# Respacing of the MLP input transposes over conv steps 6 and 7, with a new Act/Vector work split in the first hidden block

A Trainium2 kernel in raw Bass, reviewed for correctness before it was run.

## The reference

~~~python
import numpy as np
import jax
import jax.numpy as jnp
def _softmax(x, axis=-1):
    return jax.nn.softmax(x, axis=axis)
def _gelu(x):
    return jax.nn.gelu(x, approximate=True)
def _silu(x):
    return jax.nn.silu(x)
def _sigmoid(x):
    return jax.nn.sigmoid(x)
def _layernorm(x, axis=-1, eps=1e-05):
    m = jnp.mean(x, axis=axis, keepdims=True)
    v = jnp.var(x, axis=axis, keepdims=True)
    return (x - m) / jnp.sqrt(v + eps)
def _scatter_add(tgt, idx, src, axis=0):
    return tgt.at[idx].add(src)
def _segment_sum(src, seg, n):
    return jax.ops.segment_sum(src, seg, n)
kernel_name = 'mk_conv_preact_d4_conv_nchw8_r4_8d78a8'
def setup_inputs(seed: int=0):
    np.random.seed(seed)
    _w = jnp.asarray
    def _rec_inputs():
        import jax
        import jax.numpy as jnp
        _gk = jax.random.key(seed)
        x = -0.0001546 + 1 * jax.random.normal(jax.random.fold_in(_gk, 1), (4, 8, 256, 256), jnp.float32)
        return x
    x = _rec_inputs()
    def _L0_conv_setup():
        import jax, jax.numpy as jnp
        import numpy as np
        key = jax.random.key(seed)
        k1, k2, k3 = jax.random.split(key, 3)
        x = jax.random.normal(k1, (16, 8, 256, 256), dtype=jnp.float32)
        weight = jax.random.normal(k2, (8, 8, 3, 3), dtype=jnp.float32) * 0.1
        bias = jax.random.normal(k3, (8,), dtype=jnp.float32) * 0.1
        return {'x': x, 'weight': weight, 'bias': bias}
    _L0_conv_all = _L0_conv_setup()
    _L0_conv_in = {k: v for k, v in _L0_conv_all.items() if k in ('weight', 'bias')}
    del _L0_conv_all
    def _L1_conv_setup():
        import jax, jax.numpy as jnp
        import numpy as np
        key = jax.random.key(seed)
        k1, k2, k3 = jax.random.split(key, 3)
        x = jax.random.normal(k1, (16, 8, 256, 256), dtype=jnp.float32)
        weight = jax.random.normal(k2, (8, 8, 3, 3), dtype=jnp.float32) * 0.1
        bias = jax.random.normal(k3, (8,), dtype=jnp.float32) * 0.1
        return {'x': x, 'weight': weight, 'bias': bias}
    _L1_conv_all = _L1_conv_setup()
    _L1_conv_in = {k: v for k, v in _L1_conv_all.items() if k in ('weight', 'bias')}
    del _L1_conv_all
    def _L2_conv_setup():
        import jax, jax.numpy as jnp
        import numpy as np
        B, E, N, D, F = (2, 8, 256, 256, 1024)
        key = jax.random.key(seed)
        k_x, k_w1, k_w2 = jax.random.split(key, 3)
        x = jax.random.normal(k_x, (B, E, N, D), dtype=jnp.float32)
        w1 = jax.random.normal(k_w1, (E, D, F), dtype=jnp.float32) * (1.0 / np.sqrt(D))
        b1 = jnp.zeros((E, F), dtype=jnp.float32)
        w2 = jax.random.normal(k_w2, (E, F, D), dtype=jnp.float32) * (1.0 / np.sqrt(F))
        b2 = jnp.zeros((E, D), dtype=jnp.float32)
        return {'x': x, 'w1': w1, 'b1': b1, 'w2': w2, 'b2': b2}
    _L2_conv_all = _L2_conv_setup()
    _L2_conv_in = {k: v for k, v in _L2_conv_all.items() if k in ('w1', 'b1', 'w2', 'b2')}
    del _L2_conv_all
    def _L3_conv_setup():
        import jax, jax.numpy as jnp
        import numpy as np
        key = jax.random.key(seed)
        k1, k2, k3 = jax.random.split(key, 3)
        x = jax.random.normal(k1, (16, 8, 256, 256), dtype=jnp.float32)
        weight = jax.random.normal(k2, (8, 8, 3, 3), dtype=jnp.float32) * 0.1
        bias = jax.random.normal(k3, (8,), dtype=jnp.float32) * 0.1
        return {'x': x, 'weight': weight, 'bias': bias}
    _L3_conv_all = _L3_conv_setup()
    _L3_conv_in = {k: v for k, v in _L3_conv_all.items() if k in ('weight', 'bias')}
    del _L3_conv_all
    return {'x': x, 'L0_conv_weight': _L0_conv_in['weight'], 'L0_conv_bias': _L0_conv_in['bias'], 'L1_conv_weight': _L1_conv_in['weight'], 'L1_conv_bias': _L1_conv_in['bias'], 'L2_conv_w1': _L2_conv_in['w1'], 'L2_conv_b1': _L2_conv_in['b1'], 'L2_conv_w2': _L2_conv_in['w2'], 'L2_conv_b2': _L2_conv_in['b2'], 'L3_conv_weight': _L3_conv_in['weight'], 'L3_conv_bias': _L3_conv_in['bias']}
def reference(x, L0_conv_weight, L0_conv_bias, L1_conv_weight, L1_conv_bias, L2_conv_w1, L2_conv_b1, L2_conv_w2, L2_conv_b2, L3_conv_weight, L3_conv_bias):
    import jax
    import jax.numpy as jnp
    def _L0_conv_ref(x, weight, bias):
        import jax, jax.numpy as jnp
        import numpy as np
        out = jax.lax.conv_general_dilated(x, weight, window_strides=(1, 1), padding=((1, 1), (1, 1)), dimension_numbers=('NCHW', 'OIHW', 'NCHW'))
        return out + bias[None, :, None, None]
    def _L1_conv_ref(x, weight, bias):
        import jax, jax.numpy as jnp
        import numpy as np
        out = jax.lax.conv_general_dilated(x, weight, window_strides=(1, 1), padding=((1, 1), (1, 1)), dimension_numbers=('NCHW', 'OIHW', 'NCHW'))
        return out + bias[None, :, None, None]
    def _L2_conv_ref(x, w1, b1, w2, b2):
        import jax, jax.numpy as jnp
        import numpy as np
        B, E, N, D, F = (2, 8, 256, 256, 1024)
        h = jnp.einsum('bend,edf->benf', x, w1) + b1[None, :, None, :]
        h = jax.nn.gelu(h, approximate=False)
        out = jnp.einsum('benf,efd->bend', h, w2) + b2[None, :, None, :]
        return out
    def _L3_conv_ref(x, weight, bias):
        import jax, jax.numpy as jnp
        import numpy as np
        out = jax.lax.conv_general_dilated(x, weight, window_strides=(1, 1), padding=((1, 1), (1, 1)), dimension_numbers=('NCHW', 'OIHW', 'NCHW'))
        return out + bias[None, :, None, None]
    def _gn(v, G=4, eps=1e-05):
        B_, C_, H_, W_ = v.shape
        g = v.reshape(B_, G, C_ // G, H_, W_)
        m = jnp.mean(g, axis=(2, 3, 4), keepdims=True)
        s = jnp.var(g, axis=(2, 3, 4), keepdims=True)
        return ((g - m) / jnp.sqrt(s + eps)).reshape(v.shape)
    def _ln_c(v, eps=1e-06):
        m = jnp.mean(v, axis=1, keepdims=True)
        s = jnp.var(v, axis=1, keepdims=True)
        return (v - m) / jnp.sqrt(s + eps)
    def _ln_t(v, eps=1e-05):
        m = jnp.mean(v, axis=-1, keepdims=True)
        s = jnp.var(v, axis=-1, keepdims=True)
        return (v - m) / jnp.sqrt(s + eps)
    def _to_tokens(v):
        B_, C_, H_, W_ = v.shape
        return v.reshape(B_, C_, H_ * W_).transpose(0, 2, 1)
    def _from_tokens(t, like):
        B_, C_, H_, W_ = like.shape
        return t.transpose(0, 2, 1).reshape(B_, C_, H_, W_)
    x = x + _L0_conv_ref(_gn(x), L0_conv_weight, L0_conv_bias)
    x = x + _L1_conv_ref(_gn(x), L1_conv_weight, L1_conv_bias)
    x = x + _L2_conv_ref(_gn(x), L2_conv_w1, L2_conv_b1, L2_conv_w2, L2_conv_b2)
    x = x + _L3_conv_ref(_gn(x), L3_conv_weight, L3_conv_bias)
    return x
_drawn_inputs = setup_inputs
def setup_inputs(seed=0):
    import zlib
    import numpy as np
    out = dict(_drawn_inputs(seed))
    spreads = {'L2_conv_b1': (0.0, 0.284), 'L2_conv_b2': (0.0, 0.1)}
    factors = {}
    for name, (base, spread) in spreads.items():
        noise = np.random.default_rng([zlib.crc32(name.encode()), seed]).standard_normal(out[name].shape)
        drawn = base * np.exp(spread * noise) if base else spread * noise
        out[name] = jnp.asarray(drawn.astype(out[name].dtype))
    for name, factor in factors.items():
        out[name] = (out[name] * factor).astype(out[name].dtype)
    return out
~~~

## The kernel before

This version passed the check below.

Parts that the change does not touch are left out, as marked.

~~~python
from contextlib import ExitStack
import concourse.bass as bass
from concourse import mybir
ALU = mybir.AluOpType
ACT = mybir.ActivationFunctionType
F32 = mybir.dt.float32
F16 = mybir.dt.float16
U32 = mybir.dt.uint32
ds = bass.ds
P = 128
NB, NC, NH, NW = 4, 8, 256, 256
R = 8
W2 = 2
HALF_P = NC * R
NT = NH // R
NJ = NW // W2
IMG = NT * NJ
CH = 512
NCH = IMG // CH
TC = CH // NJ
NPR = NCH // 2
QUAD = 4
NQ = NCH // QUAD
PITCH = NJ + 2
GROUP = 2 * R * W2
EPS = 1e-5
NE, NF = 8, 1024
LAST = NE - 2
ENDING = ((LAST, 0, LAST), (LAST + 1, 0, LAST + 1), (LAST, 1, LAST + 2), (LAST + 1, 1, LAST + 3))
FT = NF // P
DH = W2
NPAIR = NB // 2
TT = 2 * NT
XS, WS, HS = 64.0, 256.0, 16.0
HK = 48
KH = HK + 1
ABOVE, BELOW, THIRD, DEAL = 0, 1, 2, 3
SIDE, EDGE, CWN = P, P + HALF_P, P + 2 * HALF_P
RING = 5
G_RING = 4
G2_BANK, TR_BANK, STAT_BANK = 4, 6, 5
L3_BANKS = (1, 2, 3, 0, 4)
WARM_UP = 8
WARM_TILES = 14
THIRDS_BY_ACT = ((0, 0), (11, 0), (11, 1),)
RSTD_STEPS = 3
HALO_HALF = 128
X0_CUTS = (0, 3, 5, 7, 8)
PRODUCTS = ((0, 0), (1, 0), (0, 1))
def pieces(g):
    if g == 0:
        return [(0, 1), (1, 1), (2, 2), (4, 1), (5, 1), (6, 2)]
    return [(0, 2), (2, 2), (4, 1), (5, 1), (6, 2)]
PIECES = [(g, i, n) for g in range(12) for i, n in pieces(g)]
PIECE_OF = {(g, i + k): m for m, (g, i, n) in enumerate(PIECES) for k in range(n)}
FIRST_PIECE = {g: PIECE_OF[g, 0] for g in range(12)}
ORDER = [("c", g, i) for g in range(8) for i in range(NCH)]
ORDER += [("y", b, i) for b in range(3) for i in range(NCH)]
ORDER += [("c", 8, i) for i in range(QUAD)] + [("y", 3, 0), ("y", 3, 1)]
ORDER += [("c", 8, i) for i in range(QUAD, NCH)] + [("y", 3, i) for i in range(2, NCH)]
ORDER += [("c", g, i) for g in range(9, 12) for i in range(NCH)]
X_NEW_AT = {k: n + 1 for n, k in enumerate(ORDER)}
PREPARED = {(6, 0, 1): (0, 1), (6, QUAD, 0): (2, 3), (6, QUAD, 1): (4, 5),
            (7, 0, 0): (6, 7), (7, 0, 1): (8, 9), (7, QUAD, 0): (10, 11),
            (7, QUAD, 1): (12, 13, 14, 15)}
def stat_of_step(g):
    return g if g < 8 else g + 4
def image_of_step(g):
    return g % 4
SLOTS = 3
SLOT = [g % SLOTS for g in range(8)] + [g % SLOTS for g in range(4)]
HAD = [max((f for f in range(g) if SLOT[f] == SLOT[g]), default=None) for g in range(12)]
USES = [SLOT[:g].count(SLOT[g]) for g in range(12)]
def bass_program(nc, x, consts, ones, cw, w1, w2, out):
    ctx = ExitStack()
    def at(name, offset, shape, dt):
        return nc.alloc_sbuf_tensor_at(name, shape, dt, offset=offset)
    def sem(name):
        return nc.alloc_semaphore(name)
    base = (nc.sbuf_base + 31) // 32 * 32
    X_OFF = base
    XY_OFF = X_OFF + NB * IMG * 4
    XN_OFF = XY_OFF + NB * IMG * 4
    XN_SLOT = 2 * NT * PITCH * 2
    HALO_OFF = XN_OFF + 2 * XN_SLOT
    CW_OFF = HALO_OFF + 2 * XN_SLOT
    SCR_OFF = CW_OFF + 3 * 2 * CWN * 2
    C_OFF = SCR_OFF + 2 * 2 * CH * 4
    X = at("X", X_OFF, [P, NB * IMG], F32)
    XT = at("XT", XY_OFF, [P, NPAIR, TT, DH, NC, 2, R], F16)
    YT = at("YT", XY_OFF, [P, NPAIR, TT, DH, NC, R], F32)
    XN = [at(f"XN{s}", XN_OFF + s * XN_SLOT, [P, 2, NT, PITCH], F16) for s in range(2)]
    HALO = [at(f"HALO{s}", HALO_OFF + s * XN_SLOT, [P, 2, NT, PITCH], F16) for s in range(2)]
    THIRD_OFF = XY_OFF + 3 * IMG * 4 - 2 * XN_SLOT
    XN.append(at("XN2", THIRD_OFF, [P, 2, NT, PITCH], F16))
    HALO.append(at("HALO2", THIRD_OFF + XN_SLOT, [P, 2, NT, PITCH], F16))
    HID = [at(f"HID{p}", XN_OFF + p * XN_SLOT, [P, 2, FT, CH], F16) for p in range(NPAIR)]
    W1F = at("W1F", HALO_OFF, [P, DH * NF], F32)
    W1S = at("W1S", HALO_OFF + DH * NF * 4, [P, 2, DH * NF], F16)
    W2F = at("W2F", HALO_OFF + XN_SLOT, [P, FT * NW], F32)
    W2S = at("W2S", HALO_OFF + XN_SLOT + FT * NW * 4, [P, 2, FT * NW], F16)
    PRE = at("PRE", XY_OFF + 3 * IMG * 4, [P, NCH, CH], F32)
    PRE3 = at("PRE3", XN_OFF + XN_SLOT, [P, NCH, CH], F32)
    CWF = at("CWF", XY_OFF, [P, 3, CWN], F32)
    CWT = at("CWT", CW_OFF, [P, 2, 3, CWN], F16)
    SCR = at("SCR", SCR_OFF, [P, 2, 2 * CH], F32)
    o = C_OFF
    CONST = at("CONST", o, [P, 2 * P + (FT + DH) * NE], F32); o += (2 * P + (FT + DH) * NE) * 4
    ST = at("ST", o, [P, 4, NCH, 6], F32); o += 4 * NCH * 6 * 4
    MV = at("MV", o, [P, 16, 2], F32); o += 16 * 2 * 4
    SM = at("SM", o, [P, 16, 5], F32); o += 16 * 5 * 4
    SC = at("SC", o, [P, 16, 2], F32); o += 16 * 2 * 4
    RS = at("RS", o, [P, 8], F32); o += 32
    assert o <= nc.sbuf_usable_end, (o, nc.sbuf_usable_end)
    IDF, GRP, BT = CONST[:, 0:P], CONST[:, P:2 * P], CONST[:, 2 * P:]
    HALF = RS[:, 2:3]
    PS = nc.alloc_psum_tensor("PS", [P, 8 * CH], F32)
    def bank(k, p0=0, p1=P):
        if isinstance(k, int):
            return PS[p0:p1, k * CH:(k + 1) * CH]
        return PS[p0:p1, ds(k * CH, CH)]
    def conv_bank(q):
        return q % RING if q < 8 * NCH else L3_BANKS[(q - 8 * NCH) % RING]
    def stat_psum(n, col):
        k = 0 if n == 13 else STAT_BANK
        return PS[:, k * CH + col:k * CH + col + 1]
    def pre(m):
        return PRE[:, m % NCH] if m < 3 * NCH else PRE3[:, m % NCH]
    def xt_part(m, part):
        b, j = m // NCH, m % NCH
# ... lines 131 to 138 left out
    def x_chunk(b, i, n=1):
        return X[:, b * IMG + i * CH:b * IMG + (i + n) * CH]
    x0_in = [sem(f"x0_in{k}") for k in range(4)]
    x1_in = [sem(f"x1_in{k}") for k in range(2)]
# ... lines 143 to 174 left out
    g1_mm = sem("g1_mm")
    gelu_ok = sem("gelu_ok")
    hid_hi, hid_ok = sem("hid_hi"), sem("hid_ok")
    g2_mm = sem("g2_mm")
    yt_ok = sem("yt_ok")
# ... lines 180 to 204 left out
    def _(sp):
# ... lines 206 to 214 left out
        def halos(g):
            s = SLOT[g]
            if HAD[g] is not None:
                sp.wait_ge(conv_mm, 2 * NCH * (HAD[g] + 1))
            sp.wait_ge(pads_ok[s], 1 if g < 8 else 2)
            sp.wait_ge(zero_ok[s], 2 if g < 8 else 4)
            sp.wait_ge(lo_ok, PIECE_OF[g, QUAD] + 1)
            halo_columns(sp, s, 0, NT // 2, halo_a[s])
            if (g, 0) not in THIRDS_BY_ACT:
# ... lines 224 to 232 left out
        def load_w1(e):
            if e > 0:
                sp.wait_ge(w1_ok, e)
            sp.dma_start(W1F[:], w1[e if e < NE else e - 2]).then_inc(w1_in, 16)
        def load_w2(e):
            if e > 0:
                sp.wait_ge(w2_ok, e)
            sp.dma_start(W2F[:], w2[e if e < NE else e - 2]).then_inc(w2_in, 16)
        for g in range(8):
            halos(g)
# ... lines 243 to 259 left out
    def _(pool):
# ... lines 261 to 267 left out
        def scale_and_bias(n):
# ... lines 269 to 271 left out
            pool.wait_ge(rstd_ok, RSTD_STEPS * n + 1)
            pool.tensor_scalar(t, r0, r0, SM[:, n, 4:5], ALU.mult, ALU.mult).then_inc(rstd_ok, 1)
            pool.wait_ge(rstd_ok, RSTD_STEPS * n + 2)
            pool.tensor_scalar(SC[:, n, 0:1], t, 1.5 * XS, r0, ALU.add, ALU.mult
                               ).then_inc(rstd_ok, 1)
            pool.wait_ge(rstd_ok, RSTD_STEPS * n + 3)
            pool.tensor_tensor(SC[:, n, 1:2], SM[:, n, 3:4], SC[:, n, 0:1], ALU.mult
                               ).then_inc(norm_ok, 1)
        def low_part(m):
# ... lines 281 to 285 left out
            pool.tensor_tensor(XN[s][:, 1, rows, 1:NJ + 1],
                               SCR[:, m % 2, 0:n * CH].rearrange("p (t j) -> p t j", j=NJ),
                               XN[s][:, 0, rows, 1:NJ + 1], ALU.subtract).then_inc(lo_ok, 1)
        def low_parts(g, first=0, last=None):
            for k in range(len(pieces(g)))[first:last]:
                low_part(FIRST_PIECE[g] + k)
        def pre_chunk(m):
# ... lines 293 to 298 left out
            pool.tensor_scalar(pre(m), x_chunk(b, j), SC[:, 8 + b, 0:1], SC[:, 8 + b, 1:2],
                               ALU.mult, ALU.add).then_inc(pre_ok, 1)
        pool.memset(HALF, -0.5).then_inc(half_ok, 1)
        pool.wait_ge(half_ok, 1)
# ... lines 303 to 306 left out
        pool.wait_ge(cw_whole, 1)
        pool.tensor_tensor(CWT[:, 1].rearrange("p l k -> p (l k)"), SCR[:, 0, 0:3 * CWN],
                           CWT[:, 0].rearrange("p l k -> p (l k)"), ALU.subtract
                           ).then_inc(cw_ok, 1)
# ... lines 311 to 345 left out
    def _(act):
# ... lines 347 to 354 left out
        def normalise_piece(m):
# ... lines 356 to 358 left out
            act.activation(XN[s][:, 0, i * TC:(i + n) * TC, 1:NJ + 1],
                           src.rearrange("p (t j) -> p t j", j=NJ), ACT.Identity,
                           bias=SC[:, k, 1:2], scale=SC[:, k, 0:1]).then_inc(hi_ok, 1)
            if m >= 2:
                act.wait_ge(lo_ok, m - 1)
            act.activation(SCR[:, m % 2, 0:n * CH], src, ACT.Identity,
                           bias=SC[:, k, 1:2], scale=SC[:, k, 0:1]).then_inc(xn_ok, 1)
        def slot_free(g):
            act.wait_ge(norm_ok, stat_of_step(g) + 1)
            if HAD[g] is not None:
                s, f = SLOT[g], HAD[g]
                act.wait_ge(conv_mm, 2 * NCH * (f + 1))
                act.wait_ge(halo_a[s], HALO_HALF * USES[g])
                act.wait_ge(halo_b[s], HALO_HALF * USES[g])
            if g == 8:
                act.wait_ge(hid_ok, NE * NPAIR * FT)
            if g in (8, 9):
                act.wait_ge(g2_mm, 4 * (NE - 1) + 2 * (g - 7))
            if g == 10:
                act.wait_ge(ty_mm, 3 * NCH)
        def normalise(g):
            slot_free(g)
            for k in range(len(pieces(g))):
                normalise_piece(FIRST_PIECE[g] + k)
        def xt_high(m):
            act.wait_ge(pre_mm, m + 1)
            act.copy(xt_part(m, 0), tr_bank(m)).then_inc(xt_hi, 1)
        def split_high(src, dst, landed, made, e):
            act.wait_ge(landed, 16 * e + 16)
            act.activation(dst[:, 0], src[:], ACT.Copy, scale=WS).then_inc(made, 1)
        def gelu(e, ft, a):
            act.wait_ge(g1_mm, a + 1)
            act.activation(SCR[:, ft % 2, 0:CH], bank(ft % G_RING), ACT.Gelu,
                           bias=BT[:, ds(e * FT + ft, 1)], scale=1.0 / (XS * WS)
                           ).then_inc(gelu_ok, 1)
        def first_hidden():
            for ft in range(FT):
                if ft == 0:
                    act.wait_ge(lo_ok, FIRST_PIECE[8])
                elif ft >= 2:
                    act.wait_ge(hid_ok, ft - 1)
                gelu(0, ft, ft)
                xt_high(2 * NCH + ft)
                if ft == 3:
                    split_high(W2F, W2S, w2_in, w2_hi, 0)
        def hidden(e, p):
            for ft in range(FT):
                act.wait_ge(hid_ok, e * 16 + p * FT + (ft - 1))
                gelu(e, ft, e * 16 + p * FT + ft)
        def next_w1(e):
            act.wait_ge(g1_mm, e * 16)
            split_high(W1F, W1S, w1_in, w1_hi, e)
        def result(e, p, dh):
            act.wait_ge(g2_mm, e * 4 + (p * DH + dh + 1))
            act.activation(
                yt_part(e, p, dh),
                bank(G2_BANK + dh).rearrange("p (t r) -> p t r", r=R),
                ACT.Identity, bias=BT[:, ds(e * DH + (NE * FT + dh), 1)],
                scale=1.0 / (HS * WS)).then_inc(yt_ok, 1)
        def results(e):
            for p in range(NPAIR):
                for dh in range(DH):
                    result(e, p, dh)
        act.wait_ge(cw_in, 16)
        act.activation(CWT[:, 0], CWF[:], ACT.Copy, scale=WS).then_inc(cw_hi, 1)
        act.activation(SCR[:, 0, 0:3 * CWN], CWF[:].rearrange("p l k -> p (l k)"), ACT.Copy,
                       scale=WS).then_inc(cw_whole, 1)
        act.wait_ge(cst_in, 16)
        act.wait_ge(cw_ok, 1)
        slot_free(0)
        for k in range(5):
            normalise_piece(k)
        act.wait_ge(lo_ok, PIECE_OF[0, QUAD] + 1)
        halo_thirds(act, 0, 0, NT // 2, halo_a[0])
        normalise_piece(5)
        for g in range(1, 8):
            normalise(g)
        for m in range(2 * NCH):
            xt_high(m)
            if m == NCH + 1:
# ... lines 439 to 458 left out
        def ending_hidden(k):
# ... lines 460 to 462 left out
            for ft in range(FT):
# ... lines 464 to 466 left out
                if p == 1:
                    act.wait_ge(gelu_ok, a + 1)
                    act.activation(HID[k % 2][:, 0, ft], SCR[:, ft % 2, 0:CH], ACT.Copy, scale=HS
                                   ).then_inc(hid_hi, 1)
            if k + 1 < len(ENDING):
                act.wait_ge(g1_mm, 16 * LAST + FT * (k + 1))
                split_high(W1F, W1S, w1_in, w1_hi, load + 1)
        def ending_result(k, dh):
            e, p, _ = ENDING[k]
            act.wait_ge(g2_mm, 4 * LAST + 2 * k + dh + 1)
            act.activation(
                yt_part(e, p, dh),
                bank(G2_BANK + dh).rearrange("p (t r) -> p t r", r=R),
                ACT.Identity, bias=BT[:, e * DH + NE * FT + dh:e * DH + NE * FT + dh + 1],
                scale=1.0 / (HS * WS)).then_inc(yt_ok, 1)
        for k in range(len(ENDING) - 1):
            ending_hidden(k)
# ... lines 484 to 494 left out
        def store(b):
            for i in range(0, NCH, 2):
                act.wait_ge(x_new, X_NEW_AT["c", 8 + b, i + 1])
                act.dma_start(out[b][:, i * CH:(i + 2) * CH], x_chunk(b, i, 2)
                              ).then_inc(out_done, 16)
        def last_thirds(half):
# ... lines 501 to 503 left out
            act.wait_ge(conv_mm, 2 * NCH * (HAD[11] + 1))
            act.wait_ge(lo_ok, PIECE_OF[11, NCH - 1 if half else QUAD] + 1)
            halo_thirds(act, s, half * NT // 2, (half + 1) * NT // 2, (halo_a, halo_b)[half][s])
        for g in range(9, 11):
# ... lines 508 to 518 left out
    def _(dve):
# ... lines 520 to 523 left out
        def aggregate(n):
            dve.wait_ge(bn_ok, bn_count[0])
            dve.bn_aggr(MV[:, n], ST[:, n % 4].rearrange("p c s -> p (c s)")
                        ).then_inc(mv_ok, 1)
        def deviation(n):
            dve.wait_ge(mean_mm, n + 1)
            mean = stat_psum(n, 0)
            dve.tensor_tensor(SM[:, n, 0:1], MV[:, n, 0:1], mean, ALU.subtract
                              ).then_inc(dev_ok, 1)
            dve.tensor_scalar(SM[:, n, 3:4], mean, -1.0, None, ALU.mult).then_inc(dev_ok, 1)
            dve.wait_ge(dev_ok, 2 * n + 2)
            dve.scalar_tensor_tensor(out=SM[:, n, 1:2], in0=SM[:, n, 0:1],
                                     scalar=SM[:, n, 0:1], in1=MV[:, n, 1:2],
                                     op0=ALU.mult, op1=ALU.add).then_inc(spread_ok, 1)
        def variance(n):
            dve.wait_ge(var_mm, n + 1)
            dve.tensor_scalar(SM[:, n, 2:3], stat_psum(n, 1), EPS, None, ALU.add
                              ).then_inc(var_ok, 1)
            dve.tensor_scalar(SM[:, n, 4:5], stat_psum(n, 1), EPS, -0.5 * XS, ALU.add, ALU.mult
                              ).then_inc(var_ok, 1)
        def input_stats(b, i):
# ... lines 545 to 547 left out
            elif b == 1:
                dve.wait_ge(x1_in[i // 4], 16)
            else:
                dve.wait_ge(x2_in if b == 2 else x3_in, 16)
            stats_chunk(b, x_chunk(b, i), i)
        def conv_update(g, i):
            q, xc = NCH * g + i, x_chunk(image_of_step(g), i)
            dve.wait_ge(conv_mm, 4 * (q // 2 + 1))
            dve.scalar_tensor_tensor(out=xc, in0=bank(conv_bank(q)), scalar=1.0 / (XS * WS),
                                     in1=xc, op0=ALU.mult, op1=ALU.add).then_inc(x_new, 1)
        def conv_stats(g, i):
            dve.wait_ge(x_new, X_NEW_AT["c", g, i])
            stats_chunk(4 + g, x_chunk(image_of_step(g), i), i)
        def xt_low(m):
            dve.wait_ge(xt_hi, m + 1)
            dve.tensor_tensor(xt_part(m, 1), tr_bank(m), xt_part(m, 0), ALU.subtract
                              ).then_inc(xt_lo, 1)
        def mlp_chunk(b, i):
            m = NCH * b + i
            xc = x_chunk(b, i)
            dve.wait_ge(ty_mm, m + 1)
            dve.tensor_tensor(xc, bank(TR_BANK + m % 2), xc, ALU.add).then_inc(x_new, 1)
            dve.wait_ge(x_new, X_NEW_AT["y", b, i])
            stats_chunk(12 + b, xc, i)
        def split_low(src, dst, landed, high, made, e):
            dve.wait_ge(landed, 16 * e + 16)
            dve.wait_ge(high, e + 1)
            dve.scalar_tensor_tensor(out=dst[:, 1], in0=src[:], scalar=WS, in1=dst[:, 0],
                                     op0=ALU.mult, op1=ALU.subtract).then_inc(made, 1)
        for i in range(NCH):
            input_stats(0, i)
        aggregate(0)
        deviation(0)
        variance(0)
        for i in range(NCH):
            input_stats(1, i)
        aggregate(1)
        for n in (1, 2):
            for i in range(NCH):
                input_stats(n + 1, i)
                if i == 0:
                    deviation(n)
                if i == 2:
                    variance(n)
            aggregate(n + 1)
        for g in range(8):
            for i in range(0, NCH, QUAD):
                for m in PREPARED.get((g, i, 0), ()):
                    xt_low(m)
                for k in range(QUAD):
                    conv_update(g, i + k)
                if i > 0:
                    variance(3 + g)
                for m in PREPARED.get((g, i, 1), ()):
                    xt_low(m)
                for k in range(QUAD):
                    conv_stats(g, i + k)
                if i == 0:
                    deviation(3 + g)
                if (g, i) == (7, 0):
                    split_low(W1F, W1S, w1_in, w1_hi, w1_ok, 0)
            aggregate(4 + g)
        def hidden(e, p, extra=None, first=False):
            if not first:
                dve.wait_ge(g2_mm, e * 4 + (2 * p - 2))
            for ft in range(FT):
                a = e * 16 + (p * FT + ft)
                dve.wait_ge(gelu_ok, a + 1)
                dve.tensor_scalar(HID[p][:, 0, ft], SCR[:, ft % 2, 0:CH], HS, None, ALU.mult
                                  ).then_inc(hid_hi, 1)
                dve.wait_ge(hid_hi, a + 1)
                dve.scalar_tensor_tensor(out=HID[p][:, 1, ft], in0=SCR[:, ft % 2, 0:CH],
                                         scalar=HS, in1=HID[p][:, 0, ft], op0=ALU.mult,
                                         op1=ALU.subtract).then_inc(hid_ok, 1)
                if extra is not None:
                    extra(ft)
        def next_w1(e):
            split_low(W1F, W1S, w1_in, w1_hi, w1_ok, e)
        def w2_parts(e):
            split_low(W2F, W2S, w2_in, w2_hi, w2_ok, e)
        def in_first(ft):
            xt_low(2 * NCH + ft)
            if ft == 3:
                deviation(11)
            if ft == 5:
                variance(11)
                w2_parts(0)
        hidden(0, 0, in_first, first=True)
        for j in range(NCH):
            xt_low(3 * NCH + j)
        dve.wait_ge(pre_mm, NB * NCH)
        hidden(0, 1, first=True)
        next_w1(1)
        with dve.Fori(1, LAST) as e:
            w2_parts(e)
            for p in range(NPAIR):
                hidden(e, p)
            next_w1(e + 1)
        def ending_hidden(k, extra=None):
            e, p, load = ENDING[k]
            dve.wait_ge(g2_mm, 4 * LAST + 2 * k - 2)
            for ft in range(FT):
                a = 16 * LAST + FT * k + ft
                if p == 0:
                    dve.wait_ge(gelu_ok, a + 1)
                    dve.tensor_scalar(HID[k % 2][:, 0, ft], SCR[:, ft % 2, 0:CH], HS, None,
                                      ALU.mult).then_inc(hid_hi, 1)
                dve.wait_ge(hid_hi, a + 1)
                dve.scalar_tensor_tensor(out=HID[k % 2][:, 1, ft], in0=SCR[:, ft % 2, 0:CH],
                                         scalar=HS, in1=HID[k % 2][:, 0, ft], op0=ALU.mult,
                                         op1=ALU.subtract).then_inc(hid_ok, 1)
                if extra is not None:
                    extra(ft)
            if k + 1 < len(ENDING):
                next_w1(load + 1)
        def in_third(ft):
            if ft in (4, 7):
                mlp_chunk(0, (4, 7).index(ft))
        def in_fourth(ft):
            if ft == 2:
                mlp_chunk(1, 2)
                variance(12)
            if ft in (4, 6):
                mlp_chunk(1, ft // 2 + 1)
        w2_parts(LAST)
        ending_hidden(0)
        w2_parts(LAST + 1)
        ending_hidden(1)
        w2_parts(LAST + 2)
        ending_hidden(2, in_third)
        for i in range(2, NCH):
# ... lines 679 to 681 left out
        mlp_chunk(1, 1)
        deviation(12)
        w2_parts(LAST + 3)
        ending_hidden(3, in_fourth)
        for i in range(5, NCH):
            mlp_chunk(1, i)
        aggregate(13)
        deviation(13)
        variance(13)
        for i in range(NCH):
            mlp_chunk(2, i)
        aggregate(14)
        def last_updates(g, i, n):
            for k in range(QUAD):
                conv_update(g, i + k)
                if n is not None and k == 0:
                    deviation(n)
                if n is not None and k == 1:
                    variance(n)
        last_updates(8, 0, 14)
        mlp_chunk(3, 0)
        mlp_chunk(3, 1)
        last_updates(8, QUAD, None)
        for i in range(2, NCH):
            mlp_chunk(3, i)
        aggregate(15)
        for g in range(9, 12):
            for i in range(0, NCH, QUAD):
                last_updates(g, i, 15 if (g, i) == (9, 0) else None)
    @block.tensor
    def _(pe):
        def group_mean(n):
# ... lines 714 to 716 left out
            elif n == 13:
                pe.wait_ge(gelu_ok, NE * NPAIR * FT)
            elif n == 14:
                pe.wait_ge(yt_ok, 4 * NE)
# ... lines 721 to 728 left out
        def centre(g, i):
            s, l, q = SLOT[g], g // 4, NCH * g + i
            if 8 * NCH <= q < 8 * NCH + RING:
                pe.wait_ge(gelu_ok, NE * NPAIR * FT)
                if i == 3:
                    pe.wait_ge(var_ok, 2 * 14)
# ... lines 735 to 746 left out
        def sides(g, i, part, w, signal=None):
            s, l, k = SLOT[g], g // 4, conv_bank(NCH * g + i)
            rows, last = slice(i * TC, (i + 1) * TC), signal is conv_mm
            odd = pe.matmul(bank(k, HALF_P, P), CWT[0:HALF_P, w, l, SIDE:EDGE],
                            XN[s][0:HALF_P, part, rows, 2:NJ + 2], start=False, stop=last)
            even = pe.matmul(bank(k, 0, HALF_P), CWT[HALF_P:P, w, l, SIDE:EDGE],
                             XN[s][HALF_P:P, part, rows, 0:NJ], start=False, stop=last)
            if signal is not None:
                even.then_inc(signal, 1)
                odd.then_inc(signal, 1)
        def halo(g, i, part, w, signal=None):
            s, l, k = SLOT[g], g // 4, conv_bank(NCH * g + i)
            rows, last = slice(i * TC, (i + 1) * TC), signal is conv_mm
            kh = KH if part == 0 else HK
            even = pe.matmul(bank(k, 0, HALF_P), CWT[0:kh, w, l, EDGE:CWN],
                             HALO[s][0:kh, part, rows, 0:NJ], start=False, stop=last)
            odd = pe.matmul(bank(k, HALF_P, P), CWT[HALF_P:HALF_P + kh, w, l, EDGE:CWN],
                            HALO[s][HALF_P:HALF_P + kh, part, rows, 0:NJ],
                            start=False, stop=last)
            if signal is not None:
                even.then_inc(signal, 1)
                odd.then_inc(signal, 1)
        def tiles(g, i0):
            arrived = halo_a if i0 == 0 else halo_b
            pe.wait_ge(arrived[SLOT[g]], HALO_HALF * (USES[g] + 1))
            crossed = 2 * (NCH * g + i0)
            for a, b, signal in ((0, 1, cross_mm), (2, 3, cross_mm),
                                 (1, 0, conv_mm), (3, 2, conv_mm)):
                if signal is conv_mm:
                    crossed += 4
                    pe.wait_ge(cross_mm, crossed)
                for n, (part, w) in enumerate(PRODUCTS):
                    sides(g, i0 + a, part, w, signal if n == 2 else None)
                    halo(g, i0 + b, part, w, signal if n == 2 else None)
        def before_step(g):
            if g == 0:
                pe.wait_ge(cw_ok, 1)
            pe.wait_ge(pads_ok[SLOT[g]], 1 if g < 8 else 2)
            pe.wait_ge(zero_ok[SLOT[g]], 2 if g < 8 else 4)
            pe.wait_ge(ones_in[SLOT[g]], 16 if g < 8 else 32)
        def pre_transposes(m):
            pe.wait_ge(pre_ok, m + 1)
            if m >= 2:
# ... lines 790 to 795 left out
        def result_transposes(b, i):
            m = NCH * b + i
            if m < 2:
                pe.wait_ge(xt_lo, NB * NCH)
                pe.wait_ge(yt_ok, 4 * NE - 4)
            else:
                pe.wait_ge(x_new, X_NEW_AT["y", (m - 2) // NCH, (m - 2) % NCH])
            if b >= 2:
# ... lines 804 to 810 left out
        def hidden(e, p, between=None, part_of_end=None):
            for ft in range(FT):
                if part_of_end is None:
                    a, load = e * 16 + (p * FT + ft), e
                else:
                    a, load = 16 * LAST + FT * part_of_end + ft, ENDING[part_of_end][2]
                if isinstance(e, int) and a < G_RING:
                    pe.wait_ge(x_new, X_NEW_AT["c", 7, NCH - G_RING + a])
                else:
                    pe.wait_ge(gelu_ok, a - (G_RING - 1))
                if ft == 0:
                    pe.wait_ge(w1_ok, load + 1)
                    if isinstance(e, int) and e == 0:
                        pe.wait_ge(xt_lo, 2 * NCH * (p + 1))
                n = 0
                for h in range(DH):
                    for part, w in ((0, 0), (1, 0), (0, 1)):
                        if isinstance(e, int):
                            rhs = XT[:, p, :, h, e, part, :]
                        else:
                            rhs = XT[:, p, :, h, ds(e, 1), part, :].rearrange(
                                "p t e r -> p t (e r)")
# ... lines 833 to 837 left out
                mm.then_inc(g1_mm, 1)
                if between is not None:
                    between(ft)
        def output(e, p, h, between=None, part_of_end=None):
            k = p * DH + h
            if part_of_end is None:
                done, ready, load, slot = e * 4 + k, e * 16 + p * FT, e, p
            else:
                done, ready = 4 * LAST + 2 * part_of_end + h, 16 * LAST + FT * part_of_end
                load, slot = ENDING[part_of_end][2], part_of_end % 2
            if isinstance(e, int) and 4 * e + k < 2:
                pe.wait_ge(var_ok, 2 * 12)
            else:
                pe.wait_ge(yt_ok, done - 1)
            if part_of_end == 3 and h == 1:
                pe.wait_ge(var_ok, 2 * 13)
            for ft in range(FT):
                if h == 0:
                    pe.wait_ge(hid_ok, ready + (ft + 1))
                if ft == 0 and h == 0:
                    pe.wait_ge(w2_ok, load + 1)
                for part, w in ((0, 0), (1, 0), (0, 1)):
                    mm = pe.matmul(bank(G2_BANK + h),
                                   W2S[:, w, ft * NW + h * P:ft * NW + (h + 1) * P],
                                   HID[slot][:, part, ft],
                                   start=(ft == 0 and part == 0 and w == 0),
                                   stop=(ft == FT - 1 and w == 1))
                if between is not None:
                    if ft == FT - 1:
                        mm.then_inc(g2_mm, 1)
                    between(ft)
            if between is None:
                mm.then_inc(g2_mm, 1)
        def expert(e):
            for p in range(NPAIR):
                hidden(e, p)
            for p in range(NPAIR):
                for h in range(DH):
                    output(e, p, h)
        pe.wait_ge(cst_in, 16)
        group_mean(0)
        group_variance(0)
        for _ in range(WARM_UP):
            pe.matmul(PS[:, 0:P], GRP, IDF, start=True, stop=True)
        for g in range(8):
            before_step(g)
            for i in range(0, NCH, QUAD):
                for k in range(QUAD):
                    centre(g, i + k)
                    if (g, i, k) in ((0, 0, 1), (0, 0, 3)):
                        group_mean((k + 1) // 2)
                        group_variance((k + 1) // 2)
                        for _ in range(WARM_TILES // 2):
                            pe.matmul(bank(TR_BANK), CWT[:, 0, 0, 0:P], XN[0][:, 0, 0:TC, 1:NJ + 1],
                                      start=True, stop=True)
                if i > 0:
                    group_mean(3 + g)
                for m in PREPARED.get((g, i, 0), ()):
                    pre_transposes(m)
                tiles(g, i)
                if i > 0:
                    group_variance(3 + g)
                for m in PREPARED.get((g, i, 1), ()):
                    pre_transposes(m)
        def in_first_hidden(ft):
            pre_transposes(2 * NCH + ft)
            if ft == 3:
                group_mean(11)
            if ft == 5:
                group_variance(11)
        def in_first_output(ft):
            steps = [2, 4, 5, 7, 9, 10, 12, 13]
            if h * FT + ft in steps:
                pre_transposes(3 * NCH + steps.index(h * FT + ft))
        hidden(0, 0, in_first_hidden)
        for h in range(DH):
            output(0, 0, h, in_first_output)
        hidden(0, 1)
        for h in range(DH):
            output(0, 1, h)
        with pe.Fori(1, LAST) as e:
            expert(e)
        def in_third_hidden(ft):
            if ft in (4, 7):
                result_transposes(0, (4, 7).index(ft))
        def in_third_output(ft):
            m = 2 + (h * FT + ft) // 2
            if ft % 2:
                result_transposes(m // NCH, m % NCH)
        def in_fourth_hidden(ft):
            if ft == 0:
                group_mean(12)
            if ft in (2, 4, 6):
                result_transposes(1, 1 + ft // 2)
            if ft == 2:
                group_variance(12)
        def in_fourth_output(ft):
            if h == 0 and ft in (1, 3, 5):
                result_transposes(1, 5 + ft // 2)
            if h == 1 and ft == 2:
                group_mean(13)
            if h == 1 and ft == 5:
                group_variance(13)
        between = ((None, None), (None, None), (in_third_hidden, in_third_output),
                   (in_fourth_hidden, in_fourth_output))
# ... lines 943 to 949 left out
        def last_centres(g, i, n):
            if n is not None:
                group_mean(n)
            for k in range(QUAD):
                centre(g, i + k)
                if n is not None and k == 0:
                    group_variance(n)
        results(2, 0, 1)
# ... lines 958 to 961 left out
        results(2, 6, 7)
        last_centres(8, QUAD, 14)
        results(3, 0, 1)
        tiles(8, QUAD)
        results(3, 2, 5)
        before_step(9)
        last_centres(9, 0, None)
        results(3, 6, 7)
        tiles(9, 0)
        last_centres(9, QUAD, 15)
        tiles(9, QUAD)
        for g in range(10, 12):
            before_step(g)
            for i in range(0, NCH, QUAD):
                last_centres(g, i, None)
                tiles(g, i)
    ctx.close()
CONVS = ("L0", "L1", "L3")
def conv_bands(np, weights, biases):
    bands = np.zeros((3, P, CWN), np.float32)
    for l in range(3):
# ... lines 983 to 993 left out
        for wo in range(W2):
            for below in range(2):
                ro, ky = (R - 1, 2) if below else (0, 0)
                for wi in range(W2):
                    r0 = (BELOW if below else ABOVE) + DEAL * NC * wi
                    edge[wo, r0:r0 + DEAL * NC:DEAL, :, ro] = taps[:, ky, wi - wo + 1]
                r0 = THIRD + DEAL * NC * below
# ... lines 1001 to 1006 left out
def kernel(**inputs):
# ... lines 1008 to 1027 left out
    t = {name: nc.dram_tensor(name, a.shape, F16 if name == "ones" else F32,
                              kind="ExternalInput").ap() for name, a in arrays.items()}
    out = nc.dram_tensor("out", (NB, P, IMG), F32, kind="ExternalOutput").ap()
# ... lines 1031 to 1035 left out
~~~

## The change

The change evens out the work around the boundary between the second convolution and the MLP. Transposes of prepared chunks get a third place in each half step, so chunks 10 to 13 run before the last `tiles` call. In step 7 the statistics of the first four chunks move behind the updates. In the first hidden block the Scalar engine takes over the high half of the last four `HID[0]` rows, and the W2 split and the statistics of image 3 run earlier, so that Vector is less of a bottleneck.

~~~diff
--- before.py
+++ after.py
@@ -59,11 +59,11 @@
 ORDER += [("c", 8, i) for i in range(QUAD)] + [("y", 3, 0), ("y", 3, 1)]
 ORDER += [("c", 8, i) for i in range(QUAD, NCH)] + [("y", 3, i) for i in range(2, NCH)]
 ORDER += [("c", g, i) for g in range(9, 12) for i in range(NCH)]
 X_NEW_AT = {k: n + 1 for n, k in enumerate(ORDER)}
-PREPARED = {(6, 0, 1): (0, 1), (6, QUAD, 0): (2, 3), (6, QUAD, 1): (4, 5),
-            (7, 0, 0): (6, 7), (7, 0, 1): (8, 9), (7, QUAD, 0): (10, 11),
-            (7, QUAD, 1): (12, 13, 14, 15)}
+PREPARED = {(6, 0, 2): (0, 1), (6, QUAD, 1): (2, 3), (6, QUAD, 2): (4, 5),
+            (7, 0, 1): (6, 7), (7, 0, 2): (8, 9), (7, QUAD, 0): (10, 11),
+            (7, QUAD, 1): (12, 13), (7, QUAD, 2): (14, 15)}
 def stat_of_step(g):
     return g if g < 8 else g + 4
 def image_of_step(g):
     return g % 4
@@ -397,10 +397,14 @@
                     act.wait_ge(lo_ok, FIRST_PIECE[8])
                 elif ft >= 2:
                     act.wait_ge(hid_ok, ft - 1)
                 gelu(0, ft, ft)
+                if ft >= FT // 2:
+                    act.wait_ge(gelu_ok, ft + 1)
+                    act.activation(HID[0][:, 0, ft], SCR[:, ft % 2, 0:CH], ACT.Copy, scale=HS
+                                   ).then_inc(hid_hi, 1)
                 xt_high(2 * NCH + ft)
-                if ft == 3:
+                if ft == 1:
                     split_high(W2F, W2S, w2_in, w2_hi, 0)
         def hidden(e, p):
             for ft in range(FT):
                 act.wait_ge(hid_ok, e * 16 + p * FT + (ft - 1))
@@ -591,31 +595,36 @@
                     variance(n)
             aggregate(n + 1)
         for g in range(8):
             for i in range(0, NCH, QUAD):
-                for m in PREPARED.get((g, i, 0), ()):
-                    xt_low(m)
+                for place in range(2):
+                    for m in PREPARED.get((g, i, place), ()):
+                        xt_low(m)
                 for k in range(QUAD):
                     conv_update(g, i + k)
                 if i > 0:
                     variance(3 + g)
-                for m in PREPARED.get((g, i, 1), ()):
+                for m in PREPARED.get((g, i, 2), ()):
                     xt_low(m)
-                for k in range(QUAD):
-                    conv_stats(g, i + k)
-                if i == 0:
+                if i == 0 and g >= 6:
                     deviation(3 + g)
                 if (g, i) == (7, 0):
                     split_low(W1F, W1S, w1_in, w1_hi, w1_ok, 0)
+                else:
+                    for k in range(0 if g < 7 else -QUAD, QUAD):
+                        conv_stats(g, i + k)
+                if i == 0 and g < 6:
+                    deviation(3 + g)
             aggregate(4 + g)
         def hidden(e, p, extra=None, first=False):
             if not first:
                 dve.wait_ge(g2_mm, e * 4 + (2 * p - 2))
             for ft in range(FT):
                 a = e * 16 + (p * FT + ft)
-                dve.wait_ge(gelu_ok, a + 1)
-                dve.tensor_scalar(HID[p][:, 0, ft], SCR[:, ft % 2, 0:CH], HS, None, ALU.mult
-                                  ).then_inc(hid_hi, 1)
+                if extra is None or ft < FT // 2:
+                    dve.wait_ge(gelu_ok, a + 1)
+                    dve.tensor_scalar(HID[p][:, 0, ft], SCR[:, ft % 2, 0:CH], HS, None, ALU.mult
+                                      ).then_inc(hid_hi, 1)
                 dve.wait_ge(hid_hi, a + 1)
                 dve.scalar_tensor_tensor(out=HID[p][:, 1, ft], in0=SCR[:, ft % 2, 0:CH],
                                          scalar=HS, in1=HID[p][:, 0, ft], op0=ALU.mult,
                                          op1=ALU.subtract).then_inc(hid_ok, 1)
@@ -626,13 +635,14 @@
         def w2_parts(e):
             split_low(W2F, W2S, w2_in, w2_hi, w2_ok, e)
         def in_first(ft):
             xt_low(2 * NCH + ft)
+            if ft == 2:
+                deviation(11)
             if ft == 3:
-                deviation(11)
-            if ft == 5:
+                w2_parts(0)
+            if ft == 4:
                 variance(11)
-                w2_parts(0)
         hidden(0, 0, in_first, first=True)
         for j in range(NCH):
             xt_low(3 * NCH + j)
         dve.wait_ge(pre_mm, NB * NCH)
@@ -883,28 +893,31 @@
             before_step(g)
             for i in range(0, NCH, QUAD):
                 for k in range(QUAD):
                     centre(g, i + k)
+                    if k == 1:
+                        for m in PREPARED.get((g, i, 0), ()):
+                            pre_transposes(m)
                     if (g, i, k) in ((0, 0, 1), (0, 0, 3)):
                         group_mean((k + 1) // 2)
                         group_variance((k + 1) // 2)
                         for _ in range(WARM_TILES // 2):
                             pe.matmul(bank(TR_BANK), CWT[:, 0, 0, 0:P], XN[0][:, 0, 0:TC, 1:NJ + 1],
                                       start=True, stop=True)
                 if i > 0:
                     group_mean(3 + g)
-                for m in PREPARED.get((g, i, 0), ()):
+                for m in PREPARED.get((g, i, 1), ()):
                     pre_transposes(m)
                 tiles(g, i)
                 if i > 0:
                     group_variance(3 + g)
-                for m in PREPARED.get((g, i, 1), ()):
+                for m in PREPARED.get((g, i, 2), ()):
                     pre_transposes(m)
         def in_first_hidden(ft):
             pre_transposes(2 * NCH + ft)
-            if ft == 3:
+            if ft == 2:
                 group_mean(11)
-            if ft == 5:
+            if ft == 4:
                 group_variance(11)
         def in_first_output(ft):
             steps = [2, 4, 5, 7, 9, 10, 12, 13]
             if h * FT + ft in steps:
~~~

## The check

The check is the build for the chip, then a run in the instruction-level simulator with its race detector on. The run must end, and the outputs must be finite and agree with the reference within bounds. The ways it can end:

A. it passes
B. a data race: two accesses to the same memory (SBUF, PSUM or DRAM) that nothing orders, a PSUM bank conflict among them
C. a semaphore race: a wait that different increments can meet, or an increment or clear that is not ordered with a wait and can change what the wait sees
D. deadlock or hang: instructions wait on each other for ever, whether the build finds the cycle, the simulator stops, or the run times out
E. NaN or inf turns up in an output or on the way
F. wrong values: finite, but they differ from the reference by more than the check allows
G. a read of memory that was never written or still holds another tile's data, or an access out of bounds
H. the build refuses the kernel: no space, an operand or instruction that the hardware rules do not allow, or a check of the builder such as low-precision accumulation
I. the chip stops the program with an error

## The review, before the run

**Transpose schedule.** The old places 0 and 1 become 1 and 2. Only chunks 10 to 13 really move.
- In (7, QUAD) PE runs centres 4 and 5, transposes 10 and 11, centres 6 and 7, `group_mean(10)`, transposes 12 and 13, `tiles`, `group_variance(10)`, then transposes 14 and 15.
- Two banks (`TR_BANK + m % 2`) imply that transpose m needs `xt_low(m-2)`.
- Transposes 10 and 11 need `xt_low` 8 and 9, which Vector issues in (7, 0) before `deviation(10)`.
- Transposes 12 and 13 need `xt_low` 10 and 11, which come before `conv_update(7, 4)`.
- No cycle appears in the visible code. The hidden Pool order must put `pre_chunk(12)` and `pre_chunk(13)` ahead of `scale_and_bias(10)`. That order is natural but not shown.

**Deviation moved before statistics (g >= 6).** `deviation(9)` and `deviation(10)` wait for means that PE issues after centres of the second half. Those centres need `conv_update` of chunks 0 to 2 for the five-bank ring, and these precede the deviation on Vector. Safe.

**Delayed statistics.** (7, 0) skips `conv_stats`, and (7, 4) covers k = -4..3, so chunks 0 to 7 each occur once. `aggregate(11)` still sees eight increments. Image 3 is not rewritten in between.

**W2 and statistic 11.** `split_high(W2F...)` at ft 1 precedes `w2_parts(0)` at ft 3. `group_mean(11)` and `deviation(11)` sit at ft 2, and `group_variance(11)` and `variance(11)` at ft 4. These orders agree on all engines.

**HID[0] storage.** It overlays `XN[0]`, last read in step 6. Act's writes follow `g1_mm`, which PE issues after those reads. SCR reuse is covered by `hid_ok`, because Vector's low part waits for `hid_hi`. PE reads HID after `hid_ok`. The numerics are unchanged: scale 16, fp16 output, and a residual formed from the stored high part.

**`hid_hi` in the first hidden block.** This is the place to trust least. Vector increments it for ft 0..3 and Act for ft 4..7, eight in all, so the total is right. The order at the hand-over has to be checked.
- Vector at ft 3 issues its `tensor_scalar` (fourth increment), then executes `dve.wait_ge(hid_hi, a + 1)`, which is `>= 4`. It then reads `HID[0][:, 0, 3]`.
- Act at ft 4 waits `hid_ok >= ft - 1`, which is 3, so only Vector's ft 0..2 are known to be finished. It then waits `g1_mm >= 5` and its own `gelu_ok >= 5`, copies, and increments `hid_hi`.
- PE's fifth hidden matmul group needs `gelu_ok >= 1`. The transpose before it (m = 19) should need `xt_low(17)`, which Vector issues at the end of ft 1. Neither depends on Vector's ft 3.

Nothing therefore orders Act's ft 4 increment after Vector's ft 3 increment or wait. After `hid_ok` reaches 3, Vector still has `xt_low(18)` and `deviation(11)` to do before ft 3, while Act needs only a Gelu and a Copy of 512 elements.

`hid_hi` can then reach 4 from Vector's 0, 1, 2 plus Act's 4. The wait passes while Vector's own ft 3 write is still in flight. The Trainium skill's VectorE page says the pipeline DRAIN does not make such a same-engine read-after-write safe, so this wait matters.

The existing mixed use in `ending_hidden` does not have this hole. Act's first increment there (k = 2) depends through `g1_mm` on PE's wait for `w1_ok`. Vector raises `w1_ok` in `next_w1` after all its k = 1 increments and waits. The ft 3 to ft 4 hand-over has no such link.

Later waits are fine. Act at ft 5 needs `hid_ok >= 4`, which follows Vector's ft 3, and Vector's next increment (a = 8) follows its wait for 8. An extra Act wait on `hid_hi >= ft` before the copy, or a separate semaphore, would close the gap.

Chances: A 9%, B 8%, C 73%, D 6%, E 1%, F 1%, G 1%, H 1%, I 0%.

Forecast: C.

## The result

The version failed with a semaphore race.

~~~text
SemaphoreRace: Activation (I-1050) increments semaphore 157:hid_hi from 4 to 5 and is not ordered after DVE (I-2083)'s wait for it >= 4, which can be met by DVE (I-2081) (incremented it to 4) and also by this update: on hardware the wait may pass after either.
~~~

## The repair

A later version passed the same check. Against the failing version:

~~~diff
--- before.py
+++ after.py
@@ -394,18 +394,20 @@
         def first_hidden():
             for ft in range(FT):
                 if ft == 0:
                     act.wait_ge(lo_ok, FIRST_PIECE[8])
                 elif ft >= 2:
                     act.wait_ge(hid_ok, ft - 1)
                 gelu(0, ft, ft)
                 if ft >= FT // 2:
                     act.wait_ge(gelu_ok, ft + 1)
+                    if ft == FT // 2:
+                        act.wait_ge(hid_ok, ft)
                     act.activation(HID[0][:, 0, ft], SCR[:, ft % 2, 0:CH], ACT.Copy, scale=HS
                                    ).then_inc(hid_hi, 1)
                 xt_high(2 * NCH + ft)
                 if ft == 1:
                     split_high(W2F, W2S, w2_in, w2_hi, 0)
         def hidden(e, p):
             for ft in range(FT):
                 act.wait_ge(hid_ok, e * 16 + p * FT + (ft - 1))
                 gelu(e, ft, e * 16 + p * FT + ft)
~~~

## Why

**The fault.** In the first hidden block `hid_hi` gains a second incrementing engine partway through. With `FT = NF // P` = 8, Vector's `hidden(0, 0, in_first, first=True)` runs the `tensor_scalar` only for `extra is None or ft < FT // 2`, so it increments for ft 0 to 3. Act runs the new copy under `if ft >= FT // 2:` and increments for ft 4 to 7. The total of eight is right; the hand-over from 4 to 5 is not ordered.

**Counting.** No visible line increments `hid_hi` earlier, and here `a` equals `ft`.
- Vector at ft 3 issues its `tensor_scalar`, the fourth increment, then meets `dve.wait_ge(hid_hi, a + 1)`, a wait for 4. In the message these are DVE (I-2081) and the wait of DVE (I-2083).
- Act at ft 4 makes the next increment, Activation (I-1050), "from 4 to 5".

At ft 4, before that copy, Act has these waits:
- `act.wait_ge(hid_ok, ft - 1)` asks for 3, which proves only that Vector finished ft 0 to 2.
- `g1_mm` >= 5 leads to PE, whose visible wait there is `gelu_ok >= a - (G_RING - 1)`, which is 1.
- `act.wait_ge(gelu_ok, ft + 1)` counts Act's own increments.

None reaches Vector's ft 3. Some waits of `pre_transposes` are left out above, but the tool's "not ordered after" confirms that no path exists through them.

Two orders are therefore possible. In the simulated run Vector made 4 and Act made 5. In the other, Act raises the count from 3 to 4 and Vector's wait passes without its own increment. That wait protects `in1=HID[p][:, 0, ft]`, which the `tensor_scalar` just before it writes.

**The repair.** It adds, for `ft == FT // 2`, `act.wait_ge(hid_ok, ft)`, a wait for 4. The fourth `hid_ok` increment belongs to Vector's `scalar_tensor_tensor` of ft 3, which follows the wait for `hid_hi` >= 4 on the same engine. Act's first increment now comes after that wait has passed, so only Vector's own fourth increment can meet it. This cures the fault: the early order can no longer happen.

One trip is enough. At ft 5 the existing `act.wait_ge(hid_ok, ft - 1)` already asks for 4. For ft 4 to 7 Act alone increments `hid_hi`, in order. Vector's next increment, in `hidden(0, 1, first=True)`, follows its own wait for 8.

The new wait closes no cycle. Vector's ft 3 needs `gelu_ok` >= 4 from Act's ft 3, and of the work before it `xt_low(18)` needs Act's `xt_high(18)` from ft 2; both precede the new wait in Act's order. `deviation(11)` needs PE's `group_mean(11)`, some of whose waits are left out above. The repaired version ran to its end.

**Not involved.** The new `PREPARED` places, the reordered `deviation` and `conv_stats` calls in steps 6 and 7, the earlier W2 split and the earlier statistic 11 all stay in the passing version. They can shift the timing of the race but do not create it.

**Not settled.** The failing run does not show whether its outputs would have been right.

## On a chip

It could do harm: if Act's increment lands first, Vector's wait no longer protects its read of `HID[0][:, 0, 3]`, and the Trainium skill's VectorE page (DVE Perf Modes) reports stale same-engine reads measured on trn2 when no semaphore separates two operations. A stale high part would give a wrong low part, and nothing in the code shown would report it. Whether the timing ever allows that order, and whether the `scalar_tensor_tensor` directly after the `tensor_scalar`, each over 512 columns, would read stale data, was not run.

## The review in hindsight

The review named the fault and the letter. The deciding step was to count both sides at the hand-over instead of stopping at the right total of eight: Act at ft 4 waits `hid_ok >= ft - 1`, "which is 3, so only Vector's ft 0..2 are known to be finished", while Vector's wait at ft 3 is for 4. It then followed the indirect path through PE and found `gelu_ok >= 1`. For the transposes it had to infer a wait that is left out above, and said "should"; the tool message bears the conclusion out.

Comparing with `ending_hidden`, where the same change of engine passed the check and the review traced a link through `w1_ok`, separated an ordered mixed use from this one.

Its first remedy, an Act wait on `hid_hi >= ft`, differs from the repair shown. It would order Act's increment after Vector's increment and not after Vector's wait. By the count that also rules out the early order, but it was not run.

## What to carry to other kernels

When part of a loop's work moves to another engine, both increment one semaphore and a wait at each trip asks for the count so far, a right total is not enough: at the trip where the incrementing engine changes, check what orders the new engine's first increment after the old engine's last increment or after the wait which that last increment is meant to meet. Write the awaited values at that trip as numbers, because a double-buffer wait such as `ft - 1` proves only that an older trip is done. Keep the engine's wait on its own result meaningful, since the VectorE page says that program order alone does not make a same-engine read-after-write safe.
